# A change to a kernel

A Trainium2 kernel in Tile. Each change is traced through the code before it is run; then its result is given, and at the end why.

## The inputs

From the reference program:

~~~python
kernel_name = 'mk_perceiver_d2_seqx_r4_ae4c87'
~~~

The reference program's inputs, by name, type and shape:

~~~text
x: float32 [32, 64, 256]
ctx_1024: float32 [32, 256, 256]
mask_1x1xSxS2_ik1: int32 [1, 1, 64, 256]
L0_xattn_ln1_g: float32 [256]
L0_xattn_ln1_b: float32 [256]
L0_xattn_ln2_g: float32 [256]
L0_xattn_ln2_b: float32 [256]
L0_xattn_Wq: float32 [256, 1024]
L0_xattn_Wkv: float32 [256, 2048]
L0_xattn_Wo: float32 [1024, 256]
L0_attn_Wq: float32 [256, 256]
L0_attn_bq: float32 [256]
L0_attn_Wk: float32 [256, 256]
L0_attn_bk: float32 [256]
L0_attn_Wv: float32 [256, 256]
L0_attn_bv: float32 [256]
L0_attn_gamma: float32 [256]
L0_attn_beta: float32 [256]
L0_ffn_w_gate: int32 [768, 256]
L0_ffn_w_up: int32 [768, 256]
L0_ffn_w_down: int32 [256, 768]
L1_xattn_Wq: float32 [256, 256]
L1_xattn_bq: float32 [256]
L1_xattn_Wk: float32 [256, 256]
L1_xattn_bk: float32 [256]
L1_xattn_Wv: float32 [256, 256]
L1_xattn_bv: float32 [256]
L1_xattn_Wo: float32 [256, 256]
L1_xattn_bo: float32 [256]
L1_attn_ln_w: float32 [256]
L1_attn_ln_b: float32 [256]
L1_attn_Wi: float32 [64, 256]
L1_attn_bi: float32 [64]
L1_attn_Wf: float32 [64, 256]
L1_attn_bf: float32 [64]
L1_attn_Wz: float32 [64, 256]
L1_attn_bz: float32 [64]
L1_attn_Wo: float32 [64, 256]
L1_attn_bo: float32 [64]
L1_attn_Wp: float32 [256, 64]
L1_attn_bp: float32 [256]
L1_ffn_Wr: float32 [256, 8]
L1_ffn_br: float32 [8]
L1_ffn_W1: float32 [8, 256, 1024]
L1_ffn_b1: float32 [8, 1024]
L1_ffn_W2: float32 [8, 1024, 256]
L1_ffn_b2: float32 [8, 256]
~~~

## The kernel

This version passes the check below. Parts that the changes do not touch are left out, as marked.

~~~python
from contextlib import ExitStack
import concourse.bass as bass
import concourse.tile as tile
from concourse import mybir
from concourse.masks import make_identity
from concourse._compat import with_exitstack
F32 = mybir.dt.float32
I32 = mybir.dt.int32
AF = mybir.ActivationFunctionType
ALU = mybir.AluOpType
AX = mybir.AxisListType
P = 128
B, S, D = 32, 64, 256
S2 = 256
NT = B * S
NTILE = NT // P
KD = D // P
EPS = 1e-5
PP = {}
for _n, _w in (
    ("ln1_g", 2), ("ln1_b", 2), ("ln2_g", 2), ("ln2_b", 2), ("a_bq", 2), ("x_bq", 2), ("x_bk", 2),
    ("s_lnw", 2), ("s_lnb", 2), ("s_bi", 1), ("s_bf", 1), ("s_bz", 1), ("s_bo", 1), ("b1", 64),
):
    PP[_n] = (sum(w for _, w in PP.values()), _w)
NPP = sum(w for _, w in PP.values())
ROWS = {}
# ... lines 27 to 30 left out
NROWS = sum(w for _, w in ROWS.values())
@with_exitstack
def kernel_body(ctx: ExitStack, tc: tile.TileContext, d: dict, out: bass.AP):
    nc = tc.nc
    const = ctx.enter_context(tc.tile_pool(name="const", bufs=1))
    small = ctx.enter_context(tc.tile_pool(name="small", bufs=2))
    psum = ctx.enter_context(tc.tile_pool(name="psum", bufs=2, space=bass.MemoryType.PSUM))
    def ps_mm(shape, name):
        return psum.tile(shape, F32, tag="mm", bufs=3, name=name)
    def ps_s(shape, name):
        return psum.tile(shape, F32, tag="s", bufs=2, name=name)
    def ps_pt(shape, name):
        return psum.tile(shape, F32, tag="pt", bufs=2, name=name)
    def ps_o(shape, name):
        return psum.tile(shape, F32, tag="o", bufs=1, name=name)
    turn = [0]
    def evac(o, i):
        turn[0] += 1
        if turn[0] % 2:
            nc.scalar.copy(o, i)
        else:
            nc.vector.tensor_copy(o, i)
    x = []
    for t in range(NTILE):
        xt = const.tile([P, D], F32, tag=f"x{t}", name=f"x{t}")
        nc.sync.dma_start(out=xt, in_=d["x"][t * P : (t + 1) * P, :])
        x.append(xt)
    pp = const.tile([P, NPP], F32, tag="pp", name="pp")
    nc.scalar.dma_start(out=pp, in_=d["pp"])
    rows = const.tile([P, NROWS], F32, tag="rows", name="rows")
    nc.gpsimd.dma_start(out=rows, in_=d["rows"].to_broadcast([P, NROWS]))
    def ppv(name, j=0):
        at = PP[name][0] + j
        return pp[:, at : at + 1]
    def row(name):
        at, w = ROWS[name]
        return rows[:, at : at + w]
    ident = const.tile([P, P], F32, tag="ident", name="ident")
    make_identity(nc, ident)
    headind = const.tile([P, 8], F32, tag="headind", name="headind")
    bd = const.tile([P, P], F32, tag="bd", name="bd")
    for t_, pat in ((headind, [[-16, 8]]), (bd, [[-16, 8], [0, 16]])):
        nc.gpsimd.memset(t_, 1.0)
        nc.gpsimd.affine_select(
            out=t_, in_=t_, compare_op=ALU.is_ge, fill=0.0, base=0, pattern=pat, channel_multiplier=1
        )
        neg = [[-s_, n_] for s_, n_ in pat]
        nc.gpsimd.affine_select(
            out=t_, in_=t_, compare_op=ALU.is_ge, fill=0.0, base=15, pattern=neg, channel_multiplier=-1
        )
    hm = const.tile([P, 2], F32, tag="hm", name="hm")
    nc.vector.tensor_reduce(hm, headind.rearrange("p (j i) -> p i j", i=2), AX.X, ALU.add)
    nc.vector.tensor_scalar(hm, hm, -0.25, None, ALU.mult)
    def ln_stats(srcs, name):
        n = len(srcs)
        st = small.tile([P, n, 6], F32, tag=f"st{n}", name=f"st_{name}")
        mv = small.tile([P, n, 2], F32, tag=f"mv{n}", name=f"mv_{name}")
        for i, s_ in enumerate(srcs):
            nc.vector.bn_stats(st[:, i, :], s_)
            nc.vector.bn_aggr(mv[:, i, :], st[:, i, :])
        ve = small.tile([P, n], F32, tag=f"ve{n}", name=f"ve_{name}")
        nc.vector.tensor_scalar(ve, mv[:, :, 1], EPS, None, ALU.add)
        r = small.tile([P, n], F32, tag=f"r{n}", name=f"r_{name}")
        nc.scalar.activation(r, ve, AF.Sqrt)
        nc.vector.reciprocal(r, r)
        t_ = small.tile([P, n], F32, tag=f"t{n}", name=f"t_{name}")
        nc.vector.tensor_tensor(t_, r, r, ALU.mult)
        nc.vector.tensor_tensor(t_, t_, ve, ALU.mult)
        nc.vector.tensor_scalar(t_, t_, -0.5, 1.5, ALU.mult, ALU.add)
        nc.vector.tensor_tensor(r, r, t_, ALU.mult)
        return mv, r
    def ln_apply(o, src, mv, r, i):
        nc.vector.tensor_scalar(o, src, mv[:, i, 0:1], r[:, i : i + 1], ALU.subtract, ALU.mult)
    def transposed(dst, srcs, name, g=None, b=None):
        n = len(srcs)
        for kd in range(KD):
            pst = ps_pt([P, n * P], f"tr_{name}_{kd}")
            for i, s_ in enumerate(srcs):
                nc.tensor.transpose(pst[:, i * P : (i + 1) * P], s_[:, kd * P : (kd + 1) * P], ident)
            if g is None:
                evac(dst[:, kd, :], pst)
            else:
                nc.vector.tensor_scalar(dst[:, kd, :], pst, ppv(g, kd), ppv(b, kd), ALU.mult, ALU.add)
    def load(name, shape, src, pool, eng=None, dt=F32):
        t_ = pool.tile(shape, dt, tag=name, name=name)
        (eng or nc.sync).dma_start(out=t_, in_=src)
        return t_
    G = 4
    with ExitStack() as s1:
        w = s1.enter_context(tc.tile_pool(name="s1w", bufs=1))
        p2 = s1.enter_context(tc.tile_pool(name="s1p2", bufs=2))
        p3 = s1.enter_context(tc.tile_pool(name="s1p3", bufs=3))
        wq = w.tile([P, KD, 1024], F32, tag="wq", name="wq")
        nc.scalar.dma_start(out=wq, in_=d["l0x_wq"].rearrange("(k p) n -> p k n", p=P))
        wkv = w.tile([P, KD, 2048], F32, tag="wkv", name="wkv")
        nc.scalar.dma_start(out=wkv, in_=d["l0x_wkv"].rearrange("(k p) n -> p k n", p=P))
        wo = w.tile([P, 8, D], F32, tag="wo", name="wo")
        nc.gpsimd.dma_start(out=wo, in_=d["l0x_wo"].rearrange("(k p) n -> p k n", p=P))
        qbd = []
        for i in range(2):
            q_ = w.tile([P, G, 8, P], F32, tag=f"qbd{i}", name=f"qbd{i}")
            nc.gpsimd.memset(q_, 0.0)
            qbd.append(q_)
        a_wq = load("a_wq", [P, KD, D], d["a_wq"].rearrange("(k p) n -> p k n", p=P), const, nc.gpsimd)
        a_wkv = load("a_wkv", [P, KD, 2 * D], d["a_wkv"].rearrange("(k p) n -> p k n", p=P), const, nc.gpsimd)
        latT = []
        mv, r = ln_stats(x, "x0")
        as_ = []
        for t in range(NTILE):
            a = w.tile([P, D], F32, tag=f"a{t}", name=f"a_{t}")
            ln_apply(a, x[t], mv, r, t)
            as_.append(a)
        mv, r = ln_stats(as_, "a0")
        for t in range(NTILE):
            ln_apply(as_[t], as_[t], mv, r, t)
        for g in range(B // G):
            lt = p2.tile([P, KD, G * S], F32, tag="latT", name=f"latT{g}")
            transposed(lt, as_[2 * g : 2 * g + 2], f"lat{g}", "ln2_g", "ln2_b")
            qb = qbd[g % 2]
            for j2 in range(4):
                pq = ps_mm([P, 2, G, S], f"pq{g}_{j2}")
                for jj in range(2):
                    for kd in range(KD):
                        nc.tensor.matmul(
                            pq[:, jj].rearrange("p b q -> p (b q)"),
                            wq[:, kd, (2 * j2 + jj) * P : (2 * j2 + jj + 1) * P],
                            lt[:, kd, :],
                            start=(kd == 0),
                            stop=(kd == KD - 1),
                        )
                for i in range(2):
                    h_ = slice(64 * i, 64 * i + 64)
                    for jj in range(2):
                        nc.scalar.mul(qb[h_, :, 2 * j2 + jj, 64 * i : 64 * i + 64], pq[h_, jj], 0.125)
            cx = p2.tile([P, 2 * G, D], F32, tag="cx", name=f"cx{g}")
            for b in range(G):
                nc.sync.dma_start(
                    out=cx[:, 2 * b : 2 * b + 2, :],
                    in_=d["ctx"][(g * G + b) * S2 : (g * G + b + 1) * S2, :].rearrange("(t p) d -> p t d", p=P),
                )
            mvc, rc = ln_stats([cx[:, i, :] for i in range(2 * G)], f"c{g}")
            for i in range(2 * G):
                ln_apply(cx[:, i, :], cx[:, i, :], mvc, rc, i)
            vl = oT = None
            for b in range(G):
                par = b % 2
                nm = f"{g}_{b}"
                cT = p2.tile([P, KD, S2], F32, tag="cT", name=f"cT{nm}")
                transposed(cT, [cx[:, 2 * b, :], cx[:, 2 * b + 1, :]], f"c{nm}", "ln1_g", "ln1_b")
                lc, cc = (0, S) if par == 0 else (S2, 0)
                kT = p2.tile([P, 8, S + S2], F32, tag="kT", name=f"kT{nm}")
                for j in range(8):
                    pk = ps_mm([P, S + S2], f"pk{nm}_{j}")
                    for c0, n, src in ((cc, S2, cT), (lc, S, lt[:, :, b * S : (b + 1) * S])):
                        for kd in range(KD):
                            nc.tensor.matmul(
                                pk[:, c0 : c0 + n],
                                wkv[:, kd, j * P : (j + 1) * P],
                                src[:, kd, :],
                                start=(kd == 0),
                                stop=(kd == KD - 1),
                            )
                    evac(kT[:, j, :], pk)
                v = p2.tile([P, 2, 1024], F32, tag="v", name=f"v{nm}")
                todo = [(v[:, k], cT[:, :, k * P : (k + 1) * P]) for k in range(2)]
                if par == 0:
                    vl = p2.tile([P, 1024], F32, tag="vl", name=f"vl{nm}")
                    oT = p2.tile([P, 8, P], F32, tag="oT", name=f"oT{nm}")
                    todo.append((vl, lt[:, :, b * S : b * S + P]))
                for n, (dst, src) in enumerate(todo):
                    for h2 in range(2):
                        pv = ps_mm([P, 512], f"pv{nm}_{n}_{h2}")
                        for kd in range(KD):
                            nc.tensor.matmul(
                                pv,
                                src[:, kd, :],
                                wkv[:, kd, 1024 + 512 * h2 : 1024 + 512 * (h2 + 1)],
                                start=(kd == 0),
                                stop=(kd == KD - 1),
                            )
                        evac(dst[:, 512 * h2 : 512 * (h2 + 1)], pv)
                po = ps_o([P, 8, S], f"po{nm}")
                lr = slice(64 * par, 64 * par + 64)
                for j in range(8):
                    sc = ps_s([P, S + S2], f"sc{nm}_{j}")
                    nc.tensor.matmul(sc, qb[:, b, j, :], kT[:, j, :], start=True, stop=True)
                    nmax = p3.tile([P, 1], F32, tag="nmax", name=f"nmax{nm}_{j}")
                    nc.vector.tensor_reduce(nmax, sc, AX.X, ALU.max, negate=True)
                    pr = p3.tile([P, S + S2], F32, tag="pr", name=f"pr{nm}_{j}")
                    sm = p3.tile([P, 1], F32, tag="sm", name=f"sm{nm}_{j}")
                    nc.scalar.activation(pr, sc, AF.Exp, bias=nmax, accum_out=sm)
                    nc.vector.reciprocal(sm, sm)
                    nc.vector.tensor_scalar(pr, pr, sm, None, ALU.mult)
                    pT_ps = ps_pt([P, 3, P], f"pTp{nm}_{j}")
                    for n, c0 in enumerate((cc, cc + P, 0 if par == 0 else S + S2 - P)):
                        nc.tensor.transpose(pT_ps[:, n, :], pr[:, c0 : c0 + P], ident)
                    pT = p3.tile([P, 3, P], F32, tag="pT", name=f"pT{nm}_{j}")
                    evac(pT, pT_ps)
                    for i in range(2):
                        hd = slice(j * P + 64 * i, j * P + 64 * i + 64)
                        q_ = slice(64 * i, 64 * i + 64)
                        o_ = po[q_, j, :]
                        nc.tensor.matmul(o_, v[:, 0, hd], pT[:, 0, q_], start=True, stop=False)
                        nc.tensor.matmul(o_, v[:, 1, hd], pT[:, 1, q_], start=False, stop=False)
                        nc.tensor.matmul(o_, vl[lr, hd], pT[lr, 2, q_], start=False, stop=True)
                evac(oT[:, :, 64 * par : 64 * par + 64], po)
                if par == 1:
                    t = (g * G + b) // 2
                    pw = ps_mm([P, D], f"pw{nm}")
                    for j in range(8):
                        nc.tensor.matmul(pw, oT[:, j, :], wo[:, j, :], start=(j == 0), stop=(j == 7))
                    nc.vector.tensor_tensor(x[t], pw, x[t], ALU.add)
    lw = ctx.enter_context(tc.tile_pool(name="lw", bufs=1))
    mw = ctx.enter_context(tc.tile_pool(name="mw", bufs=2))
    f_w = {}
    for name, c, n_ in (("f_wg", KD, 768), ("f_wu", KD, 768), ("f_wd", 6, D)):
        f_w[name] = lw.tile([P, c, n_], F32, tag=name, name=name)
    x_wq, x_wk, x_wv, x_wo = (
        load(n, [P, 2, D], d[n].rearrange("(k p) n -> p k n", p=P), lw) for n in ("x_wq", "x_wk", "x_wv", "x_wo")
    )
    s_w = load("s_w", [P, KD, D], d["s_w"].rearrange("(k p) n -> p k n", p=P), lw)
    s_wp = load("s_wp", [P, D], d["s_wp"], lw)
    m_wr = load("m_wr", [P, KD, 8], d["m_wr"].rearrange("(k p) n -> p k n", p=P), lw)
    m_b2 = load("m_b2", [8, D], d["m_b2"], lw)
    def load_expert(e):
        w1 = mw.tile([P, KD, 1024], F32, tag="w1", name=f"w1_{e}")
        nc.sync.dma_start(out=w1, in_=d["m_w1"][e].rearrange("(k p) n -> p k n", p=P))
        w2 = mw.tile([P, 8, D], F32, tag="w2", name=f"w2_{e}")
        nc.sync.dma_start(out=w2, in_=d["m_w2"][e].rearrange("(k p) n -> p k n", p=P))
        return w1, w2
    def normed(pool, g, name):
        src = x[4 * g : 4 * g + 4]
        mv, r = ln_stats(src, f"{name}{g}")
        xn = []
        for i in range(4):
            n_ = pool.tile([P, D], F32, tag=f"xn{i}", name=f"xn_{name}{g}_{i}")
            ln_apply(n_, src[i], mv, r, i)
            xn.append(n_)
        return xn
    with ExitStack() as s2:
        p1 = s2.enter_context(tc.tile_pool(name="s2p1", bufs=1))
        p2 = s2.enter_context(tc.tile_pool(name="s2p2", bufs=2))
        p3 = s2.enter_context(tc.tile_pool(name="s2p3", bufs=3))
        for name in ("f_wg", "f_wu", "f_wd"):
            dst = f_w[name]
            raw = load(f"{name}_i", [P, dst.shape[1], dst.shape[2]],
                       d[name].rearrange("(k p) n -> p k n", p=P), p1, nc.gpsimd, I32)
            for k in range(dst.shape[1]):
                nc.vector.tensor_scalar(dst[:, k, :], raw[:, k, :], 1.0 / 127.0, None, ALU.mult)
        for g in range(4):
            xn = normed(p2, g, "la")
            xT = p2.tile([P, KD, 512], F32, tag="xT", name=f"xT_la{g}")
            transposed(xT, xn, f"la{g}")
            qT = p2.tile([P, KD, 512], F32, tag="qT", name=f"qT{g}")
            for c in range(2):
                pq = ps_mm([P, 512], f"laq{g}_{c}")
                for kd in range(KD):
                    nc.tensor.matmul(
                        pq, a_wq[:, kd, c * P : (c + 1) * P], xT[:, kd, :], start=(kd == 0), stop=(kd == KD - 1)
                    )
                nc.scalar.activation(qT[:, c, :], pq, AF.Relu, bias=ppv("a_bq", c))
            ys = []
            for t in range(4):
                nm = f"{g}_{t}"
                tk = slice(t * P, (t + 1) * P)
                pkv = ps_mm([P, 512], f"lakv{nm}")
                for kd in range(KD):
                    nc.tensor.matmul(pkv, xT[:, kd, tk], a_wkv[:, kd, :], start=(kd == 0), stop=(kd == KD - 1))
                k_ = p3.tile([P, D], F32, tag="lak", name=f"lak{nm}")
                nc.vector.tensor_tensor(k_, pkv[:, 0:D], row("a_bk"), ALU.add)
                nc.scalar.activation(k_, k_, AF.Relu)
                v_ = p3.tile([P, 2, P + 1], F32, tag="lav", name=f"lav{nm}")
                nc.gpsimd.memset(v_[:, :, P : P + 1], 1.0)
                nc.vector.tensor_tensor(
                    v_[:, :, 0:P],
# ... lines 306 to 308 left out
                )
                pc = ps_o([P, 2, P + 8], f"lac{nm}")
                for i in range(2):
                    r_ = slice(64 * i, 64 * i + 64)
                    pk = ps_s([P, 2, P + 1], f"lakvs{nm}_{i}")
                    for c in range(2):
                        nc.tensor.matmul(
                            pk[:, c, :], k_[r_, c * P : (c + 1) * P], v_[r_, c, :], start=True, stop=True
                        )
                    kvb = p3.tile([P, 2, P + 8], F32, tag="kvb", name=f"kvb{nm}_{i}")
                    nc.vector.tensor_tensor(
                        kvb[:, :, 0:P], pk[:, :, 0:P], bd.unsqueeze(1).to_broadcast([P, 2, P]), ALU.mult
                    )
                    nc.vector.tensor_tensor(
                        kvb[:, :, P : P + 8],
                        pk[:, :, P : P + 1].to_broadcast([P, 2, 8]),
                        headind.unsqueeze(1).to_broadcast([P, 2, 8]),
                        ALU.mult,
                    )
                    for c in range(2):
                        nc.tensor.matmul(
                            pc[r_, c, :],
                            qT[:, c, t * P + 64 * i : t * P + 64 * i + 64],
                            kvb[:, c, :],
                            start=True,
                            stop=True,
                        )
                den = p3.tile([P, 2, 8], F32, tag="laden", name=f"laden{nm}")
                nc.vector.tensor_scalar(den, pc[:, :, P : P + 8], 1e-6, None, ALU.max)
                nc.vector.reciprocal(den, den)
                y = p2.tile([P, D], F32, tag=f"y{t}", name=f"y{nm}")
                for c in range(2):
                    nc.vector.tensor_tensor(
                        y[:, c * P : (c + 1) * P].rearrange("p (h e) -> p h e", h=8),
                        pc[:, c, 0:P].rearrange("p (h e) -> p h e", h=8),
                        den[:, c, :].unsqueeze(2).to_broadcast([P, 8, 16]),
                        ALU.mult,
                    )
                nc.gpsimd.tensor_tensor(y, y, xn[t], ALU.add)
                ys.append(y)
            mv, r = ln_stats(ys, f"lay{g}")
            for t in range(4):
                y = ys[t]
                ln_apply(y, y, mv, r, t)
                nc.gpsimd.tensor_tensor(y, y, row("gamma"), ALU.mult)
                nc.gpsimd.tensor_tensor(y, y, row("beta"), ALU.add)
                nc.vector.tensor_tensor(x[4 * g + t], x[4 * g + t], y, ALU.add)
        for g in range(4):
            xn = normed(p2, g, "ff")
            xT = p2.tile([P, KD, 512], F32, tag="xT", name=f"xT_ff{g}")
            transposed(xT, xn, f"ff{g}")
            hT = p2.tile([P, 6, 512], F32, tag="ffh", name=f"ffh{g}")
            for f in range(6):
                pg = ps_mm([P, 512], f"ffg{g}_{f}")
                pu = ps_s([P, 512], f"ffu{g}_{f}")
                for dst, wt in ((pg, f_w["f_wg"]), (pu, f_w["f_wu"])):
                    for kd in range(KD):
                        nc.tensor.matmul(
                            dst, wt[:, kd, f * P : (f + 1) * P], xT[:, kd, :], start=(kd == 0), stop=(kd == KD - 1)
                        )
                sg = p3.tile([P, 512], F32, tag="sg", name=f"sg{g}_{f}")
                nc.scalar.activation(sg, pg, AF.Silu)
                nc.vector.tensor_tensor(hT[:, f, :], pu, sg, ALU.mult)
            for t in range(4):
                pd = ps_mm([P, D], f"ffd{g}_{t}")
                for f in range(6):
                    nc.tensor.matmul(
# ... lines 376 to 378 left out
    with ExitStack() as s4:
        p1 = s4.enter_context(tc.tile_pool(name="s4p1", bufs=1))
        p2 = s4.enter_context(tc.tile_pool(name="s4p2", bufs=2))
        p3 = s4.enter_context(tc.tile_pool(name="s4p3", bufs=3))
        mi = p1.tile([P, S2], I32, tag="mi", name="mi")
        for i in range(2):
            nc.sync.dma_start(out=mi[64 * i : 64 * i + 64, :], in_=d["mask"])
        mb = p1.tile([P, S2], F32, tag="mb", name="mb")
        nc.vector.tensor_scalar(mb, mi, 0.0, 1e20, ALU.is_equal, ALU.mult)
        for g in range(4):
            xn = normed(p2, g, "xa")
            xT = p2.tile([P, KD, 512], F32, tag="xT", name=f"xT_xa{g}")
            transposed(xT, xn, f"xa{g}")
            q = p2.tile([P, 2, 8, 2, S], F32, tag="q", name=f"xq{g}")
            for c in range(2):
                pq = ps_mm([P, 512], f"xaq{g}_{c}")
                for kd in range(KD):
                    nc.tensor.matmul(
                        pq, x_wq[:, kd, c * P : (c + 1) * P], xT[:, kd, :], start=(kd == 0), stop=(kd == KD - 1)
                    )
                for i in range(2):
# ... lines 400 to 407 left out
            for bp in range(4):
                t = 4 * g + bp
                cT = p2.tile([P, KD, 512], F32, tag="xcT", name=f"xcT{t}")
                nc.sync.dma_start(out=cT, in_=d["ctxT"][t])
                kT = p2.tile([P, 2, 512], F32, tag="xkT", name=f"xkT{t}")
# ... lines 413 to 419 left out
                oT = p2.tile([P, 2, 2, S], F32, tag="xoT", name=f"xoT{t}")
                for b2 in range(2):
                    nm = f"{t}_{b2}"
                    b8 = 2 * bp + b2
                    v = p2.tile([P, 2, D], F32, tag="xv", name=f"xv{nm}")
# ... lines 425 to 437 left out
                    sm = p3.tile([P, 8], F32, tag="xsm", name=f"xsm{nm}")
                    for n in range(8):
# ... lines 440 to 450 left out
                        ne = p3.tile([P, S2], F32, tag="xne", name=f"xne{nm}_{n}")
                        nmax = p3.tile([P, 1], F32, tag="xnm", name=f"xnm{nm}_{n}")
                        nc.vector.tensor_tensor_reduce(ne, sc, mb, 1.0, 3.0e38, ALU.add, ALU.min, nmax)
                        pr = p3.tile([P, S2], F32, tag="xpr", name=f"xpr{nm}_{n}")
# ... lines 455 to 458 left out
                        pT = p3.tile([P, 2, P], F32, tag="xpT", name=f"xpT{nm}_{n}")
# ... lines 460 to 469 left out
                    o = p3.tile([P, 8, 16], F32, tag="xo", name=f"xo{nm}")
# ... lines 471 to 490 left out
    NB = B // 2
    with ExitStack() as s5:
        p1 = s5.enter_context(tc.tile_pool(name="s5p1", bufs=1))
        p2 = s5.enter_context(tc.tile_pool(name="s5p2", bufs=2))
        xTs = []
        for g in range(4):
# ... lines 497 to 500 left out
            xT = p1.tile([P, KD, 512], F32, tag=f"slT{g}", name=f"slT{g}")
            transposed(xT, xn, f"sl{g}", "s_lnw", "s_lnb")
            xTs.append(xT)
        def gate_tile(name):
            return p1.tile([P, NB, S + 1], F32, tag=name, name=name)
        li, lf, m, fs, iz, c_ = (gate_tile(n) for n in ("g_li", "g_lf", "g_m", "g_fs", "g_iz", "g_c"))
        z = p1.tile([P, NB, S], F32, tag="g_z", name="g_z")
        o = p1.tile([P, NB, S], F32, tag="g_o", name="g_o")
        tmp = p1.tile([P, NB, S], F32, tag="g_tmp", name="g_tmp")
        for t_, val in ((li, 0.0), (lf, -1e30), (fs, 0.0), (iz, 0.0)):
            nc.vector.memset(t_[:, :, 0:1], val)
        for n, bias in enumerate(("s_bi", "s_bf", "s_bz", "s_bo")):
            for gg in range(2):
# ... lines 514 to 529 left out
                else:
                    nc.scalar.activation((z, o)[n - 2][:, bs, :], pgv, (AF.Tanh, AF.Sigmoid)[n - 2], bias=ppv(bias))
        def flat(t_):
            return t_.rearrange("p b s -> p (b s)")
        nc.vector.tensor_tensor_scan(flat(m), flat(lf), flat(li), 0.0, ALU.add, ALU.max)
# ... lines 535 to 537 left out
        tmp2 = p1.tile([P, NB, S], F32, tag="g_tmp2", name="g_tmp2")
# ... lines 539 to 542 left out
        hT = p1.tile([P, NB, S], F32, tag="g_h", name="g_h")
# ... lines 544 to 554 left out
    E = 8
    with ExitStack() as s6:
        p1 = s6.enter_context(tc.tile_pool(name="s6p1", bufs=1))
        p2 = s6.enter_context(tc.tile_pool(name="s6p2", bufs=2))
        xTs = []
        lg = ps_o([P, NTILE, E], "lg")
        for g in range(4):
            xn = normed(p2, g, "me")
            xT = p1.tile([P, KD, 512], F32, tag=f"meT{g}", name=f"meT{g}")
# ... lines 564 to 574 left out
        def te(name):
            return p1.tile([P, NTILE, E], F32, tag=name, name=name)
        def t1(name):
            return p1.tile([P, NTILE, 1], F32, tag=name, name=name)
        def spread(t_):
            return t_.to_broadcast([P, NTILE, E])
        xs, df, pw_ = te("xs"), te("df"), te("pw")
# ... lines 582 to 587 left out
        nc.vector.tensor_tensor(dm, dm, lo, ALU.subtract)
        def mass(at, dst):
            nc.vector.tensor_tensor(df, xs, spread(at), ALU.subtract)
            nc.vector.scalar_tensor_tensor(pw_, df, 0.0, df, ALU.max, ALU.mult)
            nc.vector.tensor_reduce(dst, pw_, AX.X, ALU.add)
        mass(lo, flo)
        nc.vector.tensor_scalar(flo, flo, -1.0, None, ALU.add)
        for _ in range(25):
# ... lines 596 to 606 left out
        for e in range(E):
            w1, w2 = load_expert(e)
            for g in range(4):
                hT = p2.tile([P, 8, 512], F32, tag="meh", name=f"meh{e}_{g}")
# ... lines 611 to 617 left out
                for t in range(4):
                    t16 = 4 * g + t
                    if e == 0:
                        pgt = ps_pt([E, P], f"pgt{t16}")
                        nc.tensor.matmul(pgt, gate[:, t16, :], ident, start=True, stop=True)
                        gT = p2.tile([E, P], F32, tag="gT", name=f"gT{t16}")
# ... lines 624 to 635 left out
                    if e == E - 1:
                        nc.sync.dma_start(out=out[t16 * P : (t16 + 1) * P, :], in_=x[t16])
def _laid_out(i):
    import numpy as np
    def cols(v):
        return v.reshape(-1, P).T
    def twice(v):
        return np.concatenate([v, v]).reshape(P, 1)
    ctx = i["ctx_1024"].reshape(B, S2, D)
# ... lines 645 to 673 left out
def kernel(**inputs):
# ... lines 675 to 679 left out
    for name, a in _laid_out({k: np.asarray(v) for k, v in inputs.items()}).items():
        a = np.ascontiguousarray(a)
        arrays[f"in_{name}"] = a
        args[name] = nc.dram_tensor(f"in_{name}", a.shape, mybir.dt.from_np(a.dtype), kind="ExternalInput").ap()
    out = nc.dram_tensor("out", (NT, D), F32, kind="ExternalOutput").ap()
# ... lines 685 to 689 left out
~~~

## The check

Each version is built for the chip and then run in the instruction-level simulator with its race detector on. The run must end, and the outputs must be finite and agree with the reference within bounds. A version can fail by a data race, a semaphore race, a deadlock, NaN or inf, wrong values, a read of memory that it has not written, or a refusal by the build. The simulator fills memory that was never written with NaN and refuses most reads of bytes that still belong to an earlier tile. Tile gives a tile its slot at its first write; tiles of one tag take their slots in the order in which the code first writes them, while other ready work may be reordered; a deadlock over slots is found when the kernel is built.

## Change 1, to the kernel above

~~~diff
--- before.py
+++ after.py
@@ -34,15 +34,19 @@
     nc = tc.nc
     const = ctx.enter_context(tc.tile_pool(name="const", bufs=1))
     small = ctx.enter_context(tc.tile_pool(name="small", bufs=2))
-    psum = ctx.enter_context(tc.tile_pool(name="psum", bufs=2, space=bass.MemoryType.PSUM))
+    psum_scope = ctx.enter_context(ExitStack())
+    psum_now = [None]
+    n_bufs = {}
+    def ps(tag, shape, name):
+        return psum_now[0].tile(shape, F32, tag=tag, bufs=n_bufs[tag], name=name)
     def ps_mm(shape, name):
-        return psum.tile(shape, F32, tag="mm", bufs=3, name=name)
+        return ps("mm", shape, name)
     def ps_s(shape, name):
-        return psum.tile(shape, F32, tag="s", bufs=2, name=name)
+        return ps("s", shape, name)
     def ps_pt(shape, name):
-        return psum.tile(shape, F32, tag="pt", bufs=2, name=name)
+        return ps("pt", shape, name)
     def ps_o(shape, name):
-        return psum.tile(shape, F32, tag="o", bufs=1, name=name)
+        return ps("o", shape, name)
     turn = [0]
     def evac(o, i):
         turn[0] += 1
@@ -81,6 +85,8 @@
     hm = const.tile([P, 2], F32, tag="hm", name="hm")
     nc.vector.tensor_reduce(hm, headind.rearrange("p (j i) -> p i j", i=2), AX.X, ALU.add)
     nc.vector.tensor_scalar(hm, hm, -0.25, None, ALU.mult)
+    mhalf = const.tile([P, 16], F32, tag="mhalf", name="mhalf")
+    nc.gpsimd.memset(mhalf, -0.5)
     def ln_stats(srcs, name):
         n = len(srcs)
         st = small.tile([P, n, 6], F32, tag=f"st{n}", name=f"st_{name}")
@@ -91,8 +97,7 @@
         ve = small.tile([P, n], F32, tag=f"ve{n}", name=f"ve_{name}")
         nc.vector.tensor_scalar(ve, mv[:, :, 1], EPS, None, ALU.add)
         r = small.tile([P, n], F32, tag=f"r{n}", name=f"r_{name}")
-        nc.scalar.activation(r, ve, AF.Sqrt)
-        nc.vector.reciprocal(r, r)
+        nc.gpsimd.tensor_tensor(r, ve, mhalf[:, 0:n], ALU.pow)
         t_ = small.tile([P, n], F32, tag=f"t{n}", name=f"t_{name}")
         nc.vector.tensor_tensor(t_, r, r, ALU.mult)
         nc.vector.tensor_tensor(t_, t_, ve, ALU.mult)
@@ -116,130 +121,177 @@
         (eng or nc.sync).dma_start(out=t_, in_=src)
         return t_
     G = 4
+    SK = S2 + S
+    a_wq = load("a_wq", [P, KD, D], d["a_wq"].rearrange("(k p) n -> p k n", p=P), const, nc.gpsimd)
+    a_wkv = load("a_wkv", [P, KD, 2 * D], d["a_wkv"].rearrange("(k p) n -> p k n", p=P), const, nc.gpsimd)
     with ExitStack() as s1:
         w = s1.enter_context(tc.tile_pool(name="s1w", bufs=1))
         p2 = s1.enter_context(tc.tile_pool(name="s1p2", bufs=2))
         p3 = s1.enter_context(tc.tile_pool(name="s1p3", bufs=3))
+        psum_now[0] = s1.enter_context(tc.tile_pool(name="s1ps", bufs=1, space=bass.MemoryType.PSUM))
+        n_bufs.update(mm=2, s=2, pt=2, u=2)
         wq = w.tile([P, KD, 1024], F32, tag="wq", name="wq")
         nc.scalar.dma_start(out=wq, in_=d["l0x_wq"].rearrange("(k p) n -> p k n", p=P))
-        wkv = w.tile([P, KD, 2048], F32, tag="wkv", name="wkv")
-        nc.scalar.dma_start(out=wkv, in_=d["l0x_wkv"].rearrange("(k p) n -> p k n", p=P))
+        wk = w.tile([P, KD, 1024], F32, tag="wk", name="wk")
+        nc.scalar.dma_start(out=wk, in_=d["l0x_wkv"][:, 0:1024].rearrange("(k p) n -> p k n", p=P))
+        wv = w.tile([P, KD, 1024], F32, tag="wv", name="wv")
+        nc.scalar.dma_start(out=wv, in_=d["l0x_wkv"][:, 1024:2048].rearrange("(k p) n -> p k n", p=P))
         wo = w.tile([P, 8, D], F32, tag="wo", name="wo")
         nc.gpsimd.dma_start(out=wo, in_=d["l0x_wo"].rearrange("(k p) n -> p k n", p=P))
-        qbd = []
-        for i in range(2):
-            q_ = w.tile([P, G, 8, P], F32, tag=f"qbd{i}", name=f"qbd{i}")
-            nc.gpsimd.memset(q_, 0.0)
-            qbd.append(q_)
-        a_wq = load("a_wq", [P, KD, D], d["a_wq"].rearrange("(k p) n -> p k n", p=P), const, nc.gpsimd)
-        a_wkv = load("a_wkv", [P, KD, 2 * D], d["a_wkv"].rearrange("(k p) n -> p k n", p=P), const, nc.gpsimd)
-        latT = []
-        mv, r = ln_stats(x, "x0")
-        as_ = []
-        for t in range(NTILE):
-            a = w.tile([P, D], F32, tag=f"a{t}", name=f"a_{t}")
-            ln_apply(a, x[t], mv, r, t)
-            as_.append(a)
-        mv, r = ln_stats(as_, "a0")
-        for t in range(NTILE):
-            ln_apply(as_[t], as_[t], mv, r, t)
+        gb = w.tile([P, 4, KD, P], F32, tag="gb", name="gb")
+        for n, name in enumerate(("ln1_g", "ln1_b", "ln2_g", "ln2_b")):
+            pst = ps_pt([P, KD, P], f"gbp{n}")
+            for kd in range(KD):
+                col = p2.tile([P, P], F32, tag="gbcol", name=f"gbcol{n}_{kd}")
+                nc.vector.tensor_copy(col, ppv(name, kd).to_broadcast([P, P]))
+                nc.tensor.transpose(pst[:, kd, :], col, ident)
+            evac(gb[:, n], pst)
+        def affine(ap, n, width):
+            for k, op in ((n, ALU.mult), (n + 1, ALU.add)):
+                r_ = gb[:, k].rearrange("p k f -> p (k f)").unsqueeze(1).to_broadcast([P, width, D])
+                nc.gpsimd.tensor_tensor(ap, ap, r_, op)
+        wkT = w.tile([P, 8, D], F32, tag="wkT", name="wkT")
+        for j2 in range(4):
+            pst = ps_pt([P, 4, P], f"wkTp{j2}")
+            for jj in range(2):
+                for kd in range(KD):
+                    j = 2 * j2 + jj
+                    nc.tensor.transpose(pst[:, 2 * jj + kd, :], wk[:, kd, j * P : (j + 1) * P], ident)
+            evac(wkT[:, 2 * j2 : 2 * j2 + 2].rearrange("p j f -> p (j f)"), pst.rearrange("p a f -> p (a f)"))
         for g in range(B // G):
+            mv, r = ln_stats(x[2 * g : 2 * g + 2], f"x0_{g}")
+            la = p2.tile([P, 2, D], F32, tag="la", name=f"la{g}")
+            for i in range(2):
+                ln_apply(la[:, i, :], x[2 * g + i], mv, r, i)
+            mv, r = ln_stats([la[:, i, :] for i in range(2)], f"a0_{g}")
+            for i in range(2):
+                ln_apply(la[:, i, :], la[:, i, :], mv, r, i)
+            affine(la, 2, 2)
+            ls = p2.tile([P, 2, D], F32, tag="ls", name=f"ls{g}")
+            nc.sync.dma_start(out=ls[0:64], in_=la[64:128])
+            nc.sync.dma_start(out=ls[64:128], in_=la[0:64])
             lt = p2.tile([P, KD, G * S], F32, tag="latT", name=f"latT{g}")
-            transposed(lt, as_[2 * g : 2 * g + 2], f"lat{g}", "ln2_g", "ln2_b")
-            qb = qbd[g % 2]
+            transposed(lt, [la[:, i, :] for i in range(2)], f"lat{g}")
+            q = w.tile([P, 8, G * S], F32, tag="q", name=f"q{g}")
             for j2 in range(4):
-                pq = ps_mm([P, 2, G, S], f"pq{g}_{j2}")
+                pq = ps_mm([P, 2, G * S], f"pq{g}_{j2}")
                 for jj in range(2):
                     for kd in range(KD):
                         nc.tensor.matmul(
-                            pq[:, jj].rearrange("p b q -> p (b q)"),
+                            pq[:, jj],
                             wq[:, kd, (2 * j2 + jj) * P : (2 * j2 + jj + 1) * P],
                             lt[:, kd, :],
                             start=(kd == 0),
                             stop=(kd == KD - 1),
                         )
+                nc.scalar.mul(q[:, 2 * j2 : 2 * j2 + 2, :], pq, 0.125)
+            qk = w.tile([P, KD, G, 8, 2, S], F32, tag="qk", name=f"qk{g}")
+            for j in range(8):
+                pqk = [ps_mm([P, KD, G * S], f"pqk{g}_{j}_{i}") for i in range(2)]
+                for kd in range(KD):
+                    for i in range(2):
+                        h_ = slice(64 * i, 64 * i + 64)
+                        nc.tensor.matmul(
+                            pqk[i][:, kd], wkT[h_, j, kd * P : (kd + 1) * P], q[h_, j, :], start=True, stop=True
+                        )
                 for i in range(2):
-                    h_ = slice(64 * i, 64 * i + 64)
+                    evac(qk[:, :, :, j, i, :], pqk[i].rearrange("p k (b s) -> p k b s", b=G))
+            for bp in range(2):
+                t = 2 * g + bp
+                cx = p2.tile([P, 4, D], F32, tag="cx", name=f"cx{t}")
+                for b2 in range(2):
+                    b = 2 * t + b2
+                    nc.sync.dma_start(
+                        out=cx[:, 2 * b2 : 2 * b2 + 2, :],
+                        in_=d["ctx"][b * S2 : (b + 1) * S2, :].rearrange("(t p) d -> p t d", p=P),
+                    )
+                mvc, rc = ln_stats([cx[:, i, :] for i in range(4)], f"c{t}")
+                for i in range(4):
+                    ln_apply(cx[:, i, :], cx[:, i, :], mvc, rc, i)
+                affine(cx, 0, 4)
+                uT = w.tile([P, KD, 8, 2, 2, S], F32, tag="uT", name=f"uT{t}")
+                for b2 in range(2):
+                    nm = f"{t}_{b2}"
+                    cT = p2.tile([P, KD, SK + S], F32, tag="cT", name=f"cT{nm}")
+                    transposed(cT[:, :, S:SK], [cx[:, 2 * b2 + i, :] for i in range(2)], f"c{nm}")
+                    b4 = 2 * bp + b2
+                    for c0 in (0, SK):
+                        nc.gpsimd.tensor_copy(cT[:, :, c0 : c0 + S], lt[:, :, b4 * S : (b4 + 1) * S])
+                    lk = [la, ls] if b2 == 0 else [ls, la]
+                    prs = [p3.tile([P, 2 * SK], F32, tag="pr", name=f"pr{nm}_{jp}", bufs=5) for jp in range(4)]
+                    pT = [[], []]
                     for jj in range(2):
-                        nc.scalar.mul(qb[h_, :, 2 * j2 + jj, 64 * i : 64 * i + 64], pq[h_, jj], 0.125)
-            cx = p2.tile([P, 2 * G, D], F32, tag="cx", name=f"cx{g}")
-            for b in range(G):
-                nc.sync.dma_start(
-                    out=cx[:, 2 * b : 2 * b + 2, :],
-                    in_=d["ctx"][(g * G + b) * S2 : (g * G + b + 1) * S2, :].rearrange("(t p) d -> p t d", p=P),
-                )
-            mvc, rc = ln_stats([cx[:, i, :] for i in range(2 * G)], f"c{g}")
-            for i in range(2 * G):
-                ln_apply(cx[:, i, :], cx[:, i, :], mvc, rc, i)
-            vl = oT = None
-            for b in range(G):
-                par = b % 2
-                nm = f"{g}_{b}"
-                cT = p2.tile([P, KD, S2], F32, tag="cT", name=f"cT{nm}")
-                transposed(cT, [cx[:, 2 * b, :], cx[:, 2 * b + 1, :]], f"c{nm}", "ln1_g", "ln1_b")
-                lc, cc = (0, S) if par == 0 else (S2, 0)
-                kT = p2.tile([P, 8, S + S2], F32, tag="kT", name=f"kT{nm}")
+                        k0 = 0 if jj else S
+                        pTp = [ps_pt([P, 4, P], f"pTp{nm}_{jj}_{n}") for n in range(2)]
+                        for jp in range(4):
+                            j = 2 * jp + jj
+                            sc = ps_s([P, SK], f"sc{nm}_{j}")
+                            for kd in range(KD):
+                                nc.tensor.matmul(
+                                    sc,
+                                    qk[:, kd, b4, j].rearrange("p i s -> p (i s)"),
+                                    cT[:, kd, k0 : k0 + SK],
+                                    start=(kd == 0),
+                                    stop=(kd == KD - 1),
+                                )
+                            nmax = p3.tile([P, 1], F32, tag="nmax", name=f"nmax{nm}_{j}", bufs=4)
+                            nc.vector.tensor_reduce(nmax, sc, AX.X, ALU.max, negate=True)
+                            sm = p3.tile([P, 1], F32, tag="sm", name=f"sm{nm}_{j}", bufs=4)
+                            pr = prs[jp][:, jj * SK : (jj + 1) * SK]
+                            nc.scalar.activation(pr, sc, AF.Exp, bias=nmax, accum_out=sm)
+                            nc.vector.reciprocal(sm, sm)
+                            nc.vector.tensor_scalar(pr, pr, sm, None, ALU.mult)
+                            for n in range(2):
+                                c0 = n * P + (S if jj else 0)
+                                nc.tensor.transpose(pTp[n][:, jp, :], pr[:, c0 : c0 + P], ident)
+                        for n in range(2):
+                            pT_ = p2.tile([P, 4, P], F32, tag=f"pT{jj}{n}", name=f"pT{nm}_{jj}_{n}")
+                            evac(pT_, pTp[n])
+                            pT[jj].append(pT_)
+                    pl_ps = ps_pt([P, 4, P], f"plp{nm}")
+                    for jp in range(4):
+                        nc.tensor.transpose(pl_ps[:, jp, :], prs[jp][:, S2 : S2 + P], ident)
+                    pl = p2.tile([P, 4, P], F32, tag="pl", name=f"pl{nm}")
+                    evac(pl, pl_ps)
+                    for kd in range(KD):
+                        f_ = slice(kd * P, (kd + 1) * P)
+                        pus = [ps("u", [P, 4, P], f"pu{nm}_{kd}_{jj}") for jj in range(2)]
+                        for jj in range(2):
+                            for n in range(2):
+                                nc.tensor.matmul(
+                                    pus[jj], cx[:, 2 * b2 + n, f_], pT[jj][n], start=(n == 0), stop=False
+                                )
+                        for jj in range(2):
+                            h_ = slice(64 * jj, 64 * jj + 64)
+                            nc.tensor.matmul(pus[jj], lk[jj][h_, bp, f_], pl[h_], start=False, stop=True)
+                        for jj in range(2):
+                            evac(
+                                uT[:, kd, 4 * jj : 4 * jj + 4, :, b2, :],
+                                pus[jj].rearrange("p j (i s) -> p j i s", i=2),
+                            )
+                oT = p2.tile([P, 8, P], F32, tag="oT", name=f"oT{t}")
+                for j4 in range(2):
+                    po = ps_mm([P, 4, P], f"po{t}_{j4}")
+                    for jj in range(4):
+                        j = 4 * j4 + jj
+                        at = 4 * (j % 2) + j // 2
+                        for kd in range(KD):
+                            for i in range(2):
+                                nc.tensor.matmul(
+                                    po[64 * i : 64 * i + 64, jj, :],
+                                    wv[:, kd, j * P + 64 * i : j * P + 64 * i + 64],
+                                    uT[:, kd, at, i].rearrange("p b s -> p (b s)"),
+                                    start=(kd == 0),
+                                    stop=(kd == KD - 1),
+                                )
+                    evac(oT[:, 4 * j4 : 4 * j4 + 4, :], po)
+                pw = ps_mm([P, D], f"pw{t}")
                 for j in range(8):
-                    pk = ps_mm([P, S + S2], f"pk{nm}_{j}")
-                    for c0, n, src in ((cc, S2, cT), (lc, S, lt[:, :, b * S : (b + 1) * S])):
-                        for kd in range(KD):
-                            nc.tensor.matmul(
-                                pk[:, c0 : c0 + n],
-                                wkv[:, kd, j * P : (j + 1) * P],
-                                src[:, kd, :],
-                                start=(kd == 0),
-                                stop=(kd == KD - 1),
-                            )
-                    evac(kT[:, j, :], pk)
-                v = p2.tile([P, 2, 1024], F32, tag="v", name=f"v{nm}")
-                todo = [(v[:, k], cT[:, :, k * P : (k + 1) * P]) for k in range(2)]
-                if par == 0:
-                    vl = p2.tile([P, 1024], F32, tag="vl", name=f"vl{nm}")
-                    oT = p2.tile([P, 8, P], F32, tag="oT", name=f"oT{nm}")
-                    todo.append((vl, lt[:, :, b * S : b * S + P]))
-                for n, (dst, src) in enumerate(todo):
-                    for h2 in range(2):
-                        pv = ps_mm([P, 512], f"pv{nm}_{n}_{h2}")
-                        for kd in range(KD):
-                            nc.tensor.matmul(
-                                pv,
-                                src[:, kd, :],
-                                wkv[:, kd, 1024 + 512 * h2 : 1024 + 512 * (h2 + 1)],
-                                start=(kd == 0),
-                                stop=(kd == KD - 1),
-                            )
-                        evac(dst[:, 512 * h2 : 512 * (h2 + 1)], pv)
-                po = ps_o([P, 8, S], f"po{nm}")
-                lr = slice(64 * par, 64 * par + 64)
-                for j in range(8):
-                    sc = ps_s([P, S + S2], f"sc{nm}_{j}")
-                    nc.tensor.matmul(sc, qb[:, b, j, :], kT[:, j, :], start=True, stop=True)
-                    nmax = p3.tile([P, 1], F32, tag="nmax", name=f"nmax{nm}_{j}")
-                    nc.vector.tensor_reduce(nmax, sc, AX.X, ALU.max, negate=True)
-                    pr = p3.tile([P, S + S2], F32, tag="pr", name=f"pr{nm}_{j}")
-                    sm = p3.tile([P, 1], F32, tag="sm", name=f"sm{nm}_{j}")
-                    nc.scalar.activation(pr, sc, AF.Exp, bias=nmax, accum_out=sm)
-                    nc.vector.reciprocal(sm, sm)
-                    nc.vector.tensor_scalar(pr, pr, sm, None, ALU.mult)
-                    pT_ps = ps_pt([P, 3, P], f"pTp{nm}_{j}")
-                    for n, c0 in enumerate((cc, cc + P, 0 if par == 0 else S + S2 - P)):
-                        nc.tensor.transpose(pT_ps[:, n, :], pr[:, c0 : c0 + P], ident)
-                    pT = p3.tile([P, 3, P], F32, tag="pT", name=f"pT{nm}_{j}")
-                    evac(pT, pT_ps)
-                    for i in range(2):
-                        hd = slice(j * P + 64 * i, j * P + 64 * i + 64)
-                        q_ = slice(64 * i, 64 * i + 64)
-                        o_ = po[q_, j, :]
-                        nc.tensor.matmul(o_, v[:, 0, hd], pT[:, 0, q_], start=True, stop=False)
-                        nc.tensor.matmul(o_, v[:, 1, hd], pT[:, 1, q_], start=False, stop=False)
-                        nc.tensor.matmul(o_, vl[lr, hd], pT[lr, 2, q_], start=False, stop=True)
-                evac(oT[:, :, 64 * par : 64 * par + 64], po)
-                if par == 1:
-                    t = (g * G + b) // 2
-                    pw = ps_mm([P, D], f"pw{nm}")
-                    for j in range(8):
-                        nc.tensor.matmul(pw, oT[:, j, :], wo[:, j, :], start=(j == 0), stop=(j == 7))
-                    nc.vector.tensor_tensor(x[t], pw, x[t], ALU.add)
+                    nc.tensor.matmul(pw, oT[:, j, :], wo[:, j, :], start=(j == 0), stop=(j == 7))
+                nc.vector.tensor_tensor(x[t], pw, x[t], ALU.add)
+    psum_now[0] = psum_scope.enter_context(tc.tile_pool(name="psum", bufs=1, space=bass.MemoryType.PSUM))
+    n_bufs.clear()
+    n_bufs.update(mm=3, s=2, pt=2, o=1)
     lw = ctx.enter_context(tc.tile_pool(name="lw", bufs=1))
     mw = ctx.enter_context(tc.tile_pool(name="mw", bufs=2))
     f_w = {}
~~~

### Trace

1. Hunks in order.
- The PSUM pool becomes `psum_now[0]`, with slot counts from `n_bufs`.
- New `mhalf` [P,16], memset to -0.5 on GpSimd.
- `ln_stats`: Sqrt and reciprocal become a GpSimd `pow`.
- Stage 1 is rewritten: pool `s1ps` (mm, s, pt, u), `wk`, `wv`, `gb`, `wkT`, `la`, `ls`, `q`, `qk`, `uT`, `cT` [P,2,384], `prs`, `pT00..11`, `pl`. `a_wq` and `a_wkv` load before `s1`.
- A new pool `psum` follows `s1`: mm=3, s=2, pt=2, o=1.

2. Do the PSUM banks fit? Stage 1 has 2+2+2+2 = 8 slots. `pq`, `pqk`, `po`, `pTp`, `pus` and the `wkT` `pst` are each 512 fp32, one bank; `sc` is 320. `ps_o` is not called in stage 1. The later pool (3+2+2+1 = 8) opens after `s1` closes, so eight banks is never exceeded.

3. SBUF in stage 1, per partition, in KiB.
- `const`: x 16, `a_wq` 2, `a_wkv` 4, `ident` and `bd` 1, `pp` 0.35. The width of `rows` is left out.
- `w`: wq 8, wk 8, wv 8, wo 8, gb 4, wkT 8, q 8, qk 2·4·8·2·64·4 B = 32, uT 16; sum 100.
- `p2`, one slot: gbcol 0.5, la 2, ls 2, latT 2, cx 4, cT 3, four pT 8, pl 2, oT 4 = 27.5; two slots 55.
- `p3`: pr 5×2.5 = 12.5.
- Total about 191 plus `rows` and `small`. The Trainium skill, page "SBUF — State Buffer", gives about 208 usable. The old stage held `w` 80, `p2` 76, `p3` about 8 = 164, against 167.5 now. The margin is over 15 KiB before `rows`.

4. `pow` on GpSimd: `r`, `ve` and `mhalf` are SBUF fp32. The largest n in the printed calls is now 4, inside 16 columns. `mhalf` is written before the first `ln_stats`. ve^-0.5 equals 1/sqrt(ve), and the Newton step after it still applies. Whether GpSimd `tensor_tensor` accepts `ALU.pow`, the Trainium skill does not say; this stays an open build risk.

5. `gb`: `col[p,f] = g[kd·128+p]`, so the transpose gives `pst[f,kd,p]`, each partition holding g in feature order, if `pp` is laid out by `cols` (those lines are left out; the old `ppv(g, kd)` on feature partitions shows that meaning). `affine(la, 2, 2)` uses ln2, `affine(cx, 0, 4)` uses ln1, as before. Both run on SBUF only. The affine now precedes the transpose, so token-major `la` and `cx` carry it too, which the value path needs.

6. Scores. `wkT[c,j,d] = wk[d, j·128+c]`; j2=3 writes j=6,7 from slots `2*jj+kd`, matching `(j f)`. `qk[d,kd,b,j,i,s]` = sum over 64 channels of head (j,i) of wk·q; K=64, both operands start at partition 64i. `sc = qkᵀ·cT` equals the old q·k, which had no bias. The lhsT free size is 2·64 = 128, contiguous. The 0.125 is in `q`.

7. Do row tiles collide in `pqk`? i=0 uses rows 0–63, i=1 rows 64–127. The Trainium skill, page "PSUM — Partial Sum Buffer", forbids two row tiles writing one bank together. `pqk[0]` and `pqk[1]` are separate live tiles, so separate banks. Within one tile, kd=0 and kd=1 use one row tile; each is `start=True, stop=True` on its own columns, and clearing bits leaves kd=0's data. At j+1 both slots are reused after their `evac`, which Tile orders.

8. Key layout. `cT` holds latents at 0:64, context at 64:320, latents at 320:384; all 384 columns are written. jj=0: `k0=64`, `pr` = [ctx 256 | lat 64] at `prs` columns 0:320; `c0` = 0, 128. jj=1: `k0=0`, `pr` = [lat | ctx] at 320:640; `c0` = 64, 192, ending at 320. `prs[:, 256:384]` is latents of jj=0, then latents of jj=1, so `pl` rows 0–63 belong to jj=0 and rows 64–127 to jj=1.

9. Which latents does `lk` give? Tile t=2g+bp holds batch 2t on rows 0–63, batch 2t+1 on 64–127; `b4*S` in `lt` = bp·128 + b2·64 agrees. b2=0: jj=0 reads `la[0:64]` (batch 2t), jj=1 reads `ls[64:128]` = `la[0:64]`. b2=1: jj=0 reads `ls[0:64]` = `la[64:128]`, jj=1 reads `la[64:128]`. All four are right. The two DMAs write disjoint halves of `ls` and read `la` after `affine`. Last trip g=7, bp=1, b2=1: b=31, ctx rows 7936:8192, in bounds.

10. `pus[jj]` accumulation: n=0 with start over 128 partitions × 512 columns, n=1 adds, then the K=64 matmul adds. The two K=64 matmuls, on different row tiles, go to different banks. In bank `pus[0]`, two full-array matmuls of `pus[1]` stand between; in `pus[1]` a full 128-row matmul is followed by a row-0–63 matmul elsewhere, then the row-64–127 one. The full-array matmul holds rows 64–127 itself, so these are not two concurrent tiles of one tiling mode. This is the tightest spot. The old code put `vl[lr, hd]` with lr=64:128 directly behind a K=128 write to the same `o_`.

11. `uT` slot `4*jj+jp` holds j=2jp+jj; the reader uses `at = 4*(j%2) + j//2`: j=0→0, j=1→4, j=7→7. Both b2 are written before the `po` loop. `uT[:, kd, at, i]` is (b s) = 128 tokens in `x[t]` order.

12. Do the interleaved groups in `po` clear each other's bits? Order for one jj: (kd0,i0) start, (kd0,i1) start, (kd1,i0), (kd1,i1). By the same PSUM page, a start clears only the quadrants it writes. i=0 writes quadrants 0–1, i=1 quadrants 2–3, so the groups are independent. The next jj starts after both have stopped and leaves earlier data. All 128 × 512 elements are written before `evac`. `oT[c,j,token]` against `wo[:, j, :]` matches the old contraction.

13. Slot deadlock? Tag pt: `pTp` takes both slots for jj=0; they free at `evac` into `pT00`, `pT01`, whose older slots depend only on earlier `pus` work. jj=1 then takes them, then `pl_ps`, then the next `transposed`. Tag pr: four live, five slots; the next b2's second tile needs `prs[0]` released by the `pl_ps` transposes, which need nothing later. `q`, `qk`, `uT` have one slot, each released by readers that precede the next write. `la`, `ls` have two slots. In `small`, tags `mv2`/`r2` are used twice per g and die at `ln_apply`. No cycle forms.

14. Operand rules: `evac` into `qk` has 3 free dims (k, b, s); into `uT` 3 (j, i, s); `q` 2. The GpSimd copies into `cT` read `lt` in SBUF on the same partitions. The removed blocks held no hand-written semaphores; `x[t]` is read in trip g before its own update, and no other trip reads it.

15. No step finds a certain fault. Possible ones, in order met: refusal of `pow` on GpSimd, SBUF space with the unseen `rows`, then rounding from the reassociated fp32 products. The riskiest new access is the row-tile write into `pus[jj]`, closed by `pus = [ps("u", ...) for jj in range(2)]` giving each jj its own bank. The version is expected to pass.

Verdict before the run: it passes the check (chance of passing: 70 in 100).

### Result

The version passed the check. It also gave the right result on a Trainium2 chip.

## Why change 1 passed

A near version failed with a data race:

~~~text
PsumBankConflict: PSUM bank conflict (core 0): PE WRITE(pu0_0_0_0_433) and the earlier PE WRITE(pu0_0_0_0_433) both use PSUM bank 6, partitions 0-31, and nothing orders them: the earlier instruction is PE instruction #107 and engine PE is only synchronized with PE instructions through #104. PSUM collision: two Tensor Engine matmuls from different row tiles (stationary operands at SBUF partitions 0 and 64, tiling mode 64x128) write the same PSUM bank quadrant (partitions 0-127 and 0-127) without ordering. The PE array runs different row tiles of one tiling mode concurrently; on trn2 this is NRT error 1004 (PSUM_COLLISION) at 4 or more fp32 columns per matmul and silently wrong sums at 1-2 col [cut]
~~~

From that version to this one (the hunks that bear on the fault; one other is left out):

~~~diff
--- before.py
+++ after.py
@@ -219,71 +219,54 @@
                         nc.gpsimd.tensor_copy(cT[:, :, c0 : c0 + S], lt[:, :, b4 * S : (b4 + 1) * S])
                     lk = [la, ls] if b2 == 0 else [ls, la]
-                    for quad in range(2):
-                        pTp = [ps_pt([P, 4, P], f"pTp{nm}_{quad}_{n}") for n in range(2)]
-                        prs = []
-                        for jp in range(2):
-                            pr = p3.tile([P, 2, SK], F32, tag="pr", name=f"pr{nm}_{quad}_{jp}")
-                            for jj in range(2):
-                                j = 4 * quad + 2 * jp + jj
-                                k0 = 0 if jj else S
-                                sc = ps_s([P, SK], f"sc{nm}_{j}")
-                                for kd in range(KD):
-                                    nc.tensor.matmul(
-                                        sc,
-                                        qk[:, kd, b4, j].rearrange("p i s -> p (i s)"),
-                                        cT[:, kd, k0 : k0 + SK],
-                                        start=(kd == 0),
-                                        stop=(kd == KD - 1),
-                                    )
-                                nmax = p3.tile([P, 1], F32, tag="nmax", name=f"nmax{nm}_{j}", bufs=4)
-                                nc.vector.tensor_reduce(nmax, sc, AX.X, ALU.max, negate=True)
-                                sm = p3.tile([P, 1], F32, tag="sm", name=f"sm{nm}_{j}", bufs=4)
-                                nc.scalar.activation(pr[:, jj, :], sc, AF.Exp, bias=nmax, accum_out=sm)
-                                nc.vector.reciprocal(sm, sm)
-                                nc.vector.tensor_scalar(pr[:, jj, :], pr[:, jj, :], sm, None, ALU.mult)
-                                for n in range(2):
-                                    c0 = n * P + (S if jj else 0)
-                                    nc.tensor.transpose(
-                                        pTp[n][:, 2 * jj + jp, :], pr[:, jj, c0 : c0 + P], ident
-                                    )
-                            prs.append(pr.rearrange("p j k -> p (j k)"))
-                        pT = []
-                        for n in range(2):
-                            pT_ = p2.tile([P, 4, P], F32, tag=f"pT{n}", name=f"pT{nm}_{quad}_{n}")
-                            evac(pT_, pTp[n])
-                            pT.append(pT_)
-                        pl_ps = ps_pt([P, 2, P], f"plp{nm}_{quad}")
-                        for jp in range(2):
-                            nc.tensor.transpose(pl_ps[:, jp, :], prs[jp][:, S2 : S2 + P], ident)
-                        pl = p2.tile([P, 2, P], F32, tag="pl", name=f"pl{nm}_{quad}")
-                        evac(pl, pl_ps)
-                        pus = [ps("u", [P, 4, P], f"pu{nm}_{quad}_{kd}") for kd in range(KD)]
-                        def of_context(n):
+                    prs = [p3.tile([P, 2 * SK], F32, tag="pr", name=f"pr{nm}_{jp}", bufs=5) for jp in range(4)]
+                    pT = [[], []]
+                    for jj in range(2):
+                        k0 = 0 if jj else S
+                        pTp = [ps_pt([P, 4, P], f"pTp{nm}_{jj}_{n}") for n in range(2)]
+                        for jp in range(4):
+                            j = 2 * jp + jj
+                            sc = ps_s([P, SK], f"sc{nm}_{j}")
                             for kd in range(KD):
                                 nc.tensor.matmul(
-                                    pus[kd],
-                                    cx[:, 2 * b2 + n, kd * P : (kd + 1) * P],
-                                    pT[n],
-                                    start=(n == 0),
-                                    stop=False,
+                                    sc,
+                                    qk[:, kd, b4, j].rearrange("p i s -> p (i s)"),
+                                    cT[:, kd, k0 : k0 + SK],
+                                    start=(kd == 0),
+                                    stop=(kd == KD - 1),
                                 )
-                        def of_latents(n):
-                            for kd in range(KD):
-                                jj = (kd + n) % 2
-                                h_ = slice(64 * jj, 64 * jj + 64)
+                            nmax = p3.tile([P, 1], F32, tag="nmax", name=f"nmax{nm}_{j}", bufs=4)
+                            nc.vector.tensor_reduce(nmax, sc, AX.X, ALU.max, negate=True)
+                            sm = p3.tile([P, 1], F32, tag="sm", name=f"sm{nm}_{j}", bufs=4)
+                            pr = prs[jp][:, jj * SK : (jj + 1) * SK]
+                            nc.scalar.activation(pr, sc, AF.Exp, bias=nmax, accum_out=sm)
+                            nc.vector.reciprocal(sm, sm)
+                            nc.vector.tensor_scalar(pr, pr, sm, None, ALU.mult)
+                            for n in range(2):
+                                c0 = n * P + (S if jj else 0)
+                                nc.tensor.transpose(pTp[n][:, jp, :], pr[:, c0 : c0 + P], ident)
+                        for n in range(2):
+                            pT_ = p2.tile([P, 4, P], F32, tag=f"pT{jj}{n}", name=f"pT{nm}_{jj}_{n}")
+                            evac(pT_, pTp[n])
+                            pT[jj].append(pT_)
+                    pl_ps = ps_pt([P, 4, P], f"plp{nm}")
+                    for jp in range(4):
+                        nc.tensor.transpose(pl_ps[:, jp, :], prs[jp][:, S2 : S2 + P], ident)
+                    pl = p2.tile([P, 4, P], F32, tag="pl", name=f"pl{nm}")
+                    evac(pl, pl_ps)
+                    for kd in range(KD):
+                        f_ = slice(kd * P, (kd + 1) * P)
+                        pus = [ps("u", [P, 4, P], f"pu{nm}_{kd}_{jj}") for jj in range(2)]
+                        for jj in range(2):
+                            for n in range(2):
                                 nc.tensor.matmul(
-                                    pus[kd][:, 2 * jj : 2 * jj + 2, :],
-                                    lk[jj][h_, bp, kd * P : (kd + 1) * P],
-                                    pl[h_, :, :],
-                                    start=False,
-                                    stop=(n == 1),
+                                    pus[jj], cx[:, 2 * b2 + n, f_], pT[jj][n], start=(n == 0), stop=False
                                 )
-                        for n in range(2):
-                            of_context(n)
-                            of_latents(n)
-                        for kd in range(KD):
+                        for jj in range(2):
+                            h_ = slice(64 * jj, 64 * jj + 64)
+                            nc.tensor.matmul(pus[jj], lk[jj][h_, bp, f_], pl[h_], start=False, stop=True)
+                        for jj in range(2):
                             evac(
-                                uT[:, kd, 4 * quad : 4 * quad + 4, :, b2, :],
-                                pus[kd].rearrange("p j (i s) -> p j i s", i=2),
+                                uT[:, kd, 4 * jj : 4 * jj + 4, :, b2, :],
+                                pus[jj].rearrange("p j (i s) -> p j i s", i=2),
                             )
                 oT = p2.tile([P, 8, P], F32, tag="oT", name=f"oT{t}")
~~~

The weak place is the K=64 latent matmul into the `u` tiles, where `h_ = slice(64 * jj, 64 * jj + 64)` picks PE row tile 0 or 64. The deciding rule is in the PSUM page that step 7 cites and in the message alike: two row tiles of one tiling mode may not write the same PSUM bank quadrant unordered, and queue order does not separate them.

The near version indexed the tiles by `kd`. In `of_latents`, `jj = (kd + n) % 2` sends `pus[0]` a write from partitions 0–63 at n=0 and one from 64–127 at n=1. Both cover output partitions 0–127 of one bank; disjoint columns do not help. The message names `pu0_0_0_0_433`, bank 6 and stationary operands at partitions 0 and 64, in tiling mode 64x128. That name is `pus[0]` of the first trip, and these two `lk[jj][h_, bp, ...]` matmuls are its only K=64 writes, so they are the pair. The two `of_context(1)` matmuls issued between them gave no ordering that the checker counts.

This version has `pus = [ps("u", [P, 4, P], ...) for jj in range(2)]`. Each bank receives one K=64 write, from its own row tile, after full-row matmuls. Two live tiles with `u=2` take two banks. `pqk` is split by `i` the same way. The near version on a chip: not run.

The trace in hindsight. Step 10 decided it, giving each `jj` its own `pus` bank, the line the near version lacked; step 7 applied the same rule to `pqk`. The pass and the right chip result settle the doubts ranked in step 15: `ALU.pow` on GpSimd builds and gives the right values, SBUF fits, and the reassociated fp32 products stay within bounds. Step 3 rested on the left-out width of `rows`, step 5 on the left-out layout of `pp`, and step 4 left `pow` open for want of a page.

To carry over. When a change adds matmuls whose operands start at different partitions (K=64 at 0 and 64), list for each PSUM tile which row tiles write it. Two row tiles of one tiling mode that write the same PSUM bank quadrant need ordering between them or a PSUM tile each: neither disjoint columns nor other matmuls issued in between cleared the conflict here.
